# A change to a kernel

A Trainium2 kernel in raw Bass. Each change is traced through the code before it is run; then its result is given, and at the end why.

## The inputs

From the reference program:

~~~python
kernel_name = 'mk_adaln_d1_jaxref_r8_e7e124'
~~~

The reference program's inputs, by name, type and shape:

~~~text
L0_attn_hidden_states: float32 [8, 256, 128]
L0_attn_ln1_g: float32 [128]
L0_attn_ln1_b: float32 [128]
L0_attn_wq: float32 [128, 128]
L0_attn_bq: float32 [128]
L0_attn_wk: float32 [128, 128]
L0_attn_bk: float32 [128]
L0_attn_wv: float32 [128, 128]
L0_attn_bv: float32 [128]
L0_attn_wproj: float32 [128, 128]
L0_attn_bproj: float32 [128]
L0_attn_ln2_g: float32 [128]
L0_attn_ln2_b: float32 [128]
L0_attn_w1: float32 [128, 512]
L0_attn_b1: float32 [512]
L0_attn_w2: float32 [512, 128]
L0_attn_b2: float32 [128]
L0_ffn_Wg: float32 [8, 128, 128]
L0_ffn_Wu: float32 [8, 128, 128]
L0_ffn_Wd: float32 [8, 128, 128]
L0_ffn_Wr: float32 [128, 8]
L0_ffn_temperature: float32 [1]
L0_c: float32 [8, 128]
L0_wmod: float32 [128, 768]
~~~

## The kernel

This version passes the check below. Parts that the changes do not touch are left out, as marked.

~~~python
import struct
from contextlib import ExitStack
import concourse.bass as bass
from concourse import mybir
from concourse.alu_op_type import AluOpType as ALU
F32 = mybir.dt.float32
BF16 = mybir.dt.bfloat16
F32R = mybir.dt.float32r
ACT = mybir.ActivationFunctionType
AX_X = mybir.AxisListType.X
P = 128
B, S, D = 8, 256, 128
TPB = S // P
NT = B * TPB
NH, HD = 16, 8
H2 = NH // 2
WIN = 64
PAD = WIN // 4
LINE = S + 2 * PAD
TERMS = 6
DEEP = 3
ROWS = HD * TERMS
MROWS = ROWS + 2
VC = 2 * HD
FF = 4
E = 8
GT = 4
NG = NT // GT
GW = GT * P
# ... lines 30 to 39 left out
def build(nc, x, wqkvp, w1, w2, wg, wu, wd, wr, temp, c_t, wmod, cols, rows, ident, alpha, vmask,
          earlier, out):
    ctx = ExitStack()
    def sb(name, shape, dt=F32):
        return ctx.enter_context(nc.sbuf_tensor(name, shape, dt))
    def sem(name):
        return ctx.enter_context(nc.semaphore(name))
# ... lines 47 to 50 left out
    def after(s, n):
        return (max(n, 0) if isinstance(n, int) else n) + ahead_by.get(s.name, 0)
# ... lines 53 to 56 left out
    with ctx:
# ... lines 58 to 70 left out
        idf = sb("idf", [P, P])
# ... lines 72 to 91 left out
        x1t = [sb(f"x1t{i}", [P, LINE]) for i in range(2)]
# ... lines 93 to 103 stand in the diff
        ctxn = sb("ctxn", [P, 2, 2, D])
# ... lines 105 to 111 stand in the diff
        rc = [sb(f"rc{i}", [P, NT, E, E]) for i in range(2)]
        rsm = [sb(f"rsm{i}", [P, NT]) for i in range(3)]
        sg = [sb(f"sg{i}", [P, GW]) for i in range(2)]
        acc = sb("acc", [P, GT, D])
        fin = sb("fin", [P, GT, D])
        with ExitStack() as attention:
            vb = [attention.enter_context(nc.sbuf_tensor(f"vb{i}", [P, 2, NH, 2, 2, VC], F32)) for i in range(2)]
# ... lines 119 to 132 stand in the diff
        c_loaded, small_loaded, wa_loaded = sem("c_loaded"), sem("small_loaded"), sem("wa_loaded")
        late_loaded = sem("late_loaded")
        consts = sem("consts")
        consts_pool = sem("consts_pool")
        ones_ready = sem("ones_ready")
# ... lines 138 to 145 left out
        x1t_ready = sem("x1t_ready")
        x1v_ready = sem("x1v_ready")
        qk_done, qk_ready = sem("qk_done"), sem("qk_ready")
# ... lines 149 to 155 stand in the diff
        mt_done, mt_ready = sem("mt_done"), sem("mt_ready")
        mrow_ready = sem("mrow_ready")
        b_done, exp_done = sem("b_done"), sem("exp_done")
        pv_done = sem("pv_done")
        pvs_ready, pt_done = sem("pvs_ready"), sem("pt_done")
        norm_step = sem("norm_step")
        ctx_done, ctxt_ready = sem("ctx_done"), sem("ctxt_ready")
        proj_done, att_ready = sem("proj_done"), sem("att_ready")
# ... lines 164 to 183 left out
        ahead = [att_ready, ctxt_ready, proj_done, ctx_done, norm_step, exp_done, pv_done, pvs_ready, pt_done,
# ... lines 185 to 196 left out
        block = ctx.enter_context(nc.Block())
        def group_normed(b):
            return b - (B - NG + 1) if b >= B - NG + 1 else None
        @block.sync
# ... lines 201 to 206 stand in the diff
                                      (0, 3, 1, parts[:, :, 1, :]),
                                      (3, 2, 1, parts[:, 0:2, 1, :]),
                                      (5, 1, 1, parts[:, 0:1, 1, :])):
                    dst = scr[b, k].rearrange("t p n -> p t n")
                    sp.dma_start(dst[:, t0:t0 + n, :], src).then_inc((q_written, k_written)[k], 16)
            def read_stacks(b):
# ... lines 213 to 219 stand in the diff
                        sp.dma_start(stack[64 * r:64 * r + ROWS], rows_of[:, H2 * r:H2 * r + H2, :]
                                     ).then_inc(stack_ready, 16)
            def write_mrow(b, hf):
                sp.wait_ge(mt_ready, after(mt_ready, 2 * b + hf + 1))
# ... lines 224 to 230 stand in the diff
            sp.dma_start(cts[:], c_t).then_inc(c_loaded, 16)
            sp.dma_start(wms[:], wmod.rearrange("p (c d) -> p c d", c=6)).then_inc(c_loaded, 16)
            for dst, src in ((col, cols), (row, rows.rearrange("o (r d) -> o r d", r=2).broadcast_to([P, 2, D])),
                             (idf, ident)):
                sp.dma_start(dst[:], src).then_inc(small_loaded, 16)
            sp.dma_start(xs[:, 2:NT], x_v[:, 2:NT]).then_inc(x_rest, 16)
            sp.dma_start(wa[:], wqkvp.rearrange("p (c d) -> p c d", c=4)).then_inc(wa_loaded, 16)
# ... lines 238 to 248 stand in the diff
                                 (wgs, wg.rearrange("p (e i) -> p e i", e=E)),
# ... lines 250 to 253 left out
                    sp.dma_start(dst[:], src).then_inc(late_loaded, 16)
# ... lines 255 to 265 stand in the diff
                step(b)
            out_v = out.rearrange("b (k p) d -> p (b k) d", p=P)
            with sp.Fori(0, NG) as g:
                sp.wait_ge(fin_step, after(fin_step, 2 * g + 2))
                apart(sp)
                sp.dma_start(out_v[:, ds(GT * g, GT)], fin[:]).then_inc(out_stored, 16)
            sp.wait_ge(out_stored, after(out_stored, 16 * NG))
        @block.tensor
        def _(pe):
            def keep_busy(n):
                for _ in range(n):
                    pe.matmul(psv[:, S:2 * S], ones[:, 0:P], ones[:], start=True, stop=True)
# ... lines 278 to 280 left out
            def transpose_x(b):
                pe.wait_ge(ln_dve, after(ln_dve, 14 * (b + 1)))
                for k in range(TPB):
                    m = pe.transpose(w0b[:, k * P:(k + 1) * P], x1h[:, k, :], idf[:])
                m.then_inc(xt_done, 1)
            def project_qk(b):
                n = b % 2
                pe.wait_ge(x1t_ready, after(x1t_ready, 2 * (b + 1)))
                pe.matmul(w0b[:, 0:LINE], wa[:, 0, :], x1t[n][:], start=True, stop=True)
                pe.matmul(w1b[:, 0:LINE], wa[:, 1, :], x1t[n][:], start=True, stop=True
                          ).then_inc(qk_done, 1)
            def project_v(b, eo):
                n = b % 2
                pe.wait_ge(x1v_ready, after(x1v_ready, b + 1))
                for sel in range(2):
                    j, at = 2 * eo + sel, 32 * eo + P * sel
# ... lines 297 to 361 stand in the diff
            def gather_context(b):
                pe.wait_ge(norm_step, after(norm_step, 6 * (b + 1)))
                for eo in range(2):
                    for half in range(2):
                        at = 32 * eo + WIN * half
                        dst = w1b[:, at:at + 2 * P].rearrange("p (s q) -> p s q", s=2)[:, :, 0:WIN]
# ... lines 368 to 370 left out
            def project_out(b):
                pe.wait_ge(ctxt_ready, after(ctxt_ready, b + 1))
                for k in range(TPB):
                    m = pe.matmul(w1b[:, k * P:(k + 1) * P], ctxt[:, k * P:(k + 1) * P], wa[:, 3, :],
                                  start=True, stop=True)
# ... lines 376 to 396 stand in the diff
                          ).then_inc(w1_done, 1)
            for s in ahead:
# ... lines 399 to 419 left out
            modulation(7, bk[1])
            pe.wait_ge(qk_ready, after(qk_ready, 4))
            transpose_x(1)
            project_qk(1)
            pe.wait_ge(qk_ready, after(qk_ready, 8))
# ... lines 425 to 507 stand in the diff
            def second(g, c):
                if c == 0 and g:
                    pe.wait_ge(comb_step, after(comb_step, 3 * g - 2))
                pe.wait_ge(gelu_done, after(gelu_done, FF * g + c + 1))
# ... lines 512 to 515 left out
            def turn_normed(g, bank):
                pe.wait_ge(ln3_step, after(ln3_step, 13 * (g + 1)))
                if g < 2:
                    pe.wait_ge(h2t_ready, after(h2t_ready, NG))
                for k in range(GT):
                    m = pe.transpose(bank[:, k * P:(k + 1) * P], xh2[g % 2][:, k, :], idf[:])
                m.then_inc(t3_done, 1)
# ... lines 523 to 549 left out
            for g in range(NG):
                for c in range(FF):
                    if g < NG - 1:
                        first(g + 1, c)
                    second(g, c)
                    if c == 2 and g == NG - 1:
                        router(1)
# ... lines 557 to 563 stand in the diff
            for u in range(E * NG):
# ... lines 565 to 576 left out
        def _(act):
            def copy_mod(b, bank):
                act.wait_ge(mod_done, after(mod_done, b + 1))
                act.activation(modb[:, ds(b, 1), CA, :], bank[:, 0:D], ACT.Identity, bias=1.0).then_inc(mod_ready, 1)
                act.activation(modb[:, ds(b, 1), SA:, :], bank[:, D:4 * D], ACT.Copy).then_inc(mod_ready, 1)
            def copy_xt(b):
# ... lines 583 to 588 stand in the diff
                pads = x1t[n][:].rearrange("p (a c) -> p a c", a=2)
                act.activation(pads[:, 0, 0:PAD], ends[:, 0, :], ACT.Identity, bias=col[:, LN1B:LN1B + 1],
                               scale=col[:, LN1G:LN1G + 1])
                act.activation(pads[:, 1, LINE // 2 - PAD:], ends[:, 1, :], ACT.Identity,
                               bias=col[:, LN1B:LN1B + 1], scale=col[:, LN1G:LN1G + 1]).then_inc(x1t_ready, 1)
# ... lines 594 to 601 stand in the diff
                               ).then_inc(qk_ready, 1)
                act.activation(qk[:, 1, :], w1b[:, 0:LINE], ACT.Identity, bias=col[:, BK:BK + 1]
                               ).then_inc(qk_ready, 1)
                act.activation(parts[:, 0, 1, :], w1b[:, 0:LINE], ACT.Identity, bias=col[:, BK:BK + 1]
                               ).then_inc(qk_ready, 1)
            def copy_v(b):
                n = b % 2
                act.wait_ge(v_done, after(v_done, 2 * (b + 1)))
                act.wait_ge(pv_done, after(pv_done, 4 * (b - 1)))
                for eo in range(2):
                    for half in range(2):
                        p = slice(WIN * half, WIN * half + WIN)
# ... lines 614 to 629 stand in the diff
                act.activation(ctxt[:], w1b[:, PAD:PAD + S], ACT.Identity, bias=col[:, BV:BV + 1]
                               ).then_inc(ctxt_ready, 1)
            def copy_pv(b, eo):
                act.wait_ge(pv_done, after(pv_done, 4 * b + 2 * eo + 2))
                act.wait_ge(pt_done, after(pt_done, 2 * b + eo))
# ... lines 635 to 641 stand in the diff
            copy_mod(0, bk[0])
            copy_mod(1, bk[1])
            act.wait_ge(modt_done, after(modt_done, 1))
            act.activation(modt[:, 0, :], w0b[:, 0:B], ACT.Copy).then_inc(modt_ready, 1)
            act.activation(modt[:, 1, :], w0b[:, B:2 * B], ACT.Identity, bias=1.0).then_inc(modt_ready, 1)
# ... lines 647 to 651 left out
            copy_xt(0)
            copy_qk(0)
            copy_mod(5, bk[5])
            copy_mod(6, bk[0])
            copy_xt(1)
# ... lines 657 to 698 stand in the diff
            def copy_h3t(g, bank):
                act.wait_ge(t3_done, after(t3_done, g + 1))
                for j in range(2):
                    b = 2 * g + j
                    for dst in (h3t[:, S * b:S * (b + 1)], h3part[:, S * b:S * (b + 1)]):
                        act.activation(dst, bank[:, S * j:S * (j + 1)], ACT.Identity, bias=modt[:, 0, b:b + 1],
                                       scale=modt[:, 1, b:b + 1]).then_inc(h3t_ready, 1)
# ... lines 706 to 709 left out
            def silu(u, e):
                act.wait_ge(gate_done, after(gate_done, u + 1))
                act.wait_ge(hh_ready, after(hh_ready, u - 1))
                act.activation(sg[e % 2][:], bk[e % 2][:], ACT.Silu).then_inc(silu_done, 1)
            for g in range(NG):
                for c in range(FF):
                    act.wait_ge(w1_done, after(w1_done, FF * g + c + 1))
                    act.wait_ge(w2_done, after(w2_done, FF * (g - 1) + c + 1))
                    act.activation(gt[:, c, :], bk[2 + c][:], ACT.Gelu, bias=col[:, B1 + c:B1 + c + 1]
                                   ).then_inc(gelu_done, 1)
                    if g == 0 and c == 3:
                        act.wait_ge(late_loaded, after(late_loaded, 128))
                        weight_part(0)
# ... lines 723 to 733 stand in the diff
                for dst, factor in ((2, -1.0 / 0.1), (3, -1.0 / 0.3)) if j else ((1, -1.0),):
                    act.activation(rt[dst][:, tiles], rt[0][:, tiles], ACT.Exp, scale=factor).then_inc(rt_exp, 1)
# ... lines 736 to 753 left out
        def _(pool):
# ... lines 755 to 758 left out
            def first_root_x(b):
                pool.wait_ge(ln_dve, after(ln_dve, 14 * b + 5))
                root(rs[:, 0:TPB], ve[:, 0:TPB], TPB, ln_pool)
            def norm_x(b):
# ... lines 763 to 772 left out
            def second_root_x(b):
                pool.wait_ge(ln_dve, after(ln_dve, 14 * b + 12))
                root(rs[:, 0:TPB], ve[:, 0:TPB], TPB, ln_pool)
            def root_tokens(g):
                pool.wait_ge(ln2_step, after(ln2_step, 9 * (g + 1)))
                root(rs[:, 0:GT], ve[:, 0:GT], GT, ln2_root)
            def copy_x1v(b):
                n = b % 2
                pool.wait_ge(x1t_ready, after(x1t_ready, 2 * (b + 1)))
# ... lines 782 to 788 stand in the diff
                pool.tensor_copy(high, src).then_inc(mp_step, 1)
                pool.wait_ge(mp_step, after(mp_step, 4 * b + 2 * hf + 1))
                pool.tensor_tensor(low, src, high, ALU.subtract).then_inc(mp_step, 1)
# ... lines 792 to 795 left out
            pool.memset(vb[0][:], 0.0).then_inc(consts_pool, 1)
            pool.memset(vb[1][:], 0.0).then_inc(consts_pool, 1)
# ... lines 798 to 803 left out
            norm_x(1)
            second_root_x(1)
            copy_x1v(0)
            first_root_x(2)
# ... lines 808 to 834 stand in the diff
                pool.wait_ge(h3t_ready, after(h3t_ready, 4 * (g + 1)))
                tokens = slice(GW * g, GW * (g + 1))
# ... lines 837 to 871 left out
        def _(dve):
# ... lines 873 to 882 left out
            def ln_a(b):
                stats(lambda k: xs[:, ds(TPB * b + k, 1), :], ln_dve, 14 * b, TPB, st, mv, ve[:, 0:TPB])
            def ln_b(b):
                dve.wait_ge(ln_pool, after(ln_pool, 5 * b + 1))
                for k in range(TPB):
                    standard(xh[:, k, :], xs[:, ds(TPB * b + k, 1), :], mv[:, k, 0:1], rs[:, k:k + 1]
                             ).then_inc(ln_dve, 1)
            def ln_c(b):
                dve.wait_ge(ln_dve, after(ln_dve, 14 * b + 7))
                dve.wait_ge(ln_pool, after(ln_pool, 5 * b + 3))
                stats(lambda k: h1[:, k, :], ln_dve, 14 * b + 7, TPB, st, mv, ve[:, 0:TPB])
            def ln_d(b):
                dve.wait_ge(ln_pool, after(ln_pool, 5 * b + 5))
                dve.wait_ge(xt_done, after(xt_done, b))
                for k in range(TPB):
                    standard(x1h[:, k, :], h1[:, k, :], mv[:, k, 0:1], rs[:, k:k + 1]).then_inc(ln_dve, 1)
            def spread_sc(b0, n):
                dve.tensor_copy(scb[:, b0:b0 + n, :],
# ... lines 901 to 906 stand in the diff
                else:
                    dve.wait_ge(parts_step, after(parts_step, 3 * b + 1))
# ... lines 909 to 923 stand in the diff
                sums = pst[:].rearrange("p (h f v) -> p h f v", h=NH, v=VC)
                dve.wait_ge(norm_step, after(norm_step, base))
                dve.reciprocal(rsum[:], sums[:, :, :, HD]).then_inc(norm_step, 1)
                dve.wait_ge(norm_step, after(norm_step, base + 1))
                dve.tensor_tensor(fac[:], rsum[:], alph[:, eo:eo + 1, :].broadcast_to([P, NH, 2]), ALU.mult
                                  ).then_inc(norm_step, 1)
                dve.wait_ge(norm_step, after(norm_step, base + 2))
                dve.wait_ge(ctx_done, after(ctx_done, b))
                dst = ctxn[:, eo, :, :].rearrange("p f (h d) -> p h f d", d=HD)
# ... lines 933 to 941 left out
            def ln2_stats(g):
                dve.wait_ge(att_ready, after(att_ready, 2 * (g + 1)))
                stats(lambda k: res[:, GT * g + k, :], ln2_step, 9 * g, GT, st, mv, ve[:, 0:GT])
# ... lines 945 to 964 left out
# ... lines 965 to 971 stand in the diff
# ... lines 972 to 1000 left out
            ln_a(2)
            ln_b(2)
            cut_qk(1, 0)
            cut_qk(1, 1)
# ... lines 1005 to 1059 stand in the diff
            gate(GB)
            def combine(g):
                dve.wait_ge(w2_done, after(w2_done, FF * (g + 1)))
# ... lines 1063 to 1093 left out
            def route(part, step):
                t0, t1 = ROUTED[part]
# ... lines 1096 to 1166 left out
            def accumulate(g, e, beside=range(0)):
# ... lines 1168 to 1172 left out
                for k in range(GT):
                    src, w = bk[4 + e % 2][:, k * P:(k + 1) * P], rt[2][:, ds(GT * g + k, 1), e]
# ... lines 1175 to 1214 left out
def downs_after(u):
    first = E * (NG - 1)
# ... lines 1217 to 1221 left out
ROUTED = ((0, NT // 2), (NT // 2, NT))
# ... lines 1223 to 1236 left out
    for sel in range(2):
        for eo in range(2):
# ... lines 1239 to 1271 left out
~~~

## The check

Each version is built for the chip and then run in the instruction-level simulator with its race detector on. The run must end, and the outputs must be finite and agree with the reference within bounds. A version can fail by a data race, a semaphore race, a deadlock, NaN or inf, wrong values, a read of memory that it has not written, or a refusal by the build. The simulator fills memory that was never written with NaN and refuses most reads of bytes that still belong to an earlier tile.

## Change 1, to the kernel above

~~~diff
--- before.py
+++ after.py
@@ -93,11 +93,10 @@
         x1v = [sb(f"x1v{i}", [P, LINE]) for i in range(2)]
         qk = sb("qk", [P, 2, LINE])
         qkr = sb("qkr", [P, 2, LINE])
-        parts = sb("parts", [P, 3, 2, LINE], BF16)
         nm = sb("nm", [P, 8, H2])
         mp = sb("mp", [P, 2, 2, 2, H2], BF16)
-        mt = sb("mt", [4 * H2, S], BF16)
-        prob = [sb(f"prob{i}", [P, H2, 2, WIN]) for i in range(2)]
+        mt = [sb(f"mt{i}", [4 * H2, S], BF16) for i in range(2)]
+        prob = sb("prob", [P, 2, H2, 2, WIN])
         pvs = sb("pvs", [P, 4, P])
         rsum = sb("rsum", [P, NH, 2])
         fac = sb("fac", [P, NH, 2])
@@ -105,7 +104,6 @@
         ctxt = sb("ctxt", [P, S])
         xh2 = [sb(f"xh2{i}", [P, GT, D]) for i in range(2)]
         h2t = sb("h2t", [P, NT * P])
-        gt = sb("gt", [P, FF, GW])
         resb = sb("resb", [P, GT, D])
         comb = sb("comb", [P, GT, D])
         rt = [sb(f"rt{i}", [P, NT, E]) for i in range(5)]
@@ -119,14 +117,18 @@
             qst = [[attention.enter_context(nc.sbuf_tensor(f"qst{i}{eo}", [P, H2, LINE], BF16)) for eo in range(2)]
                    for i in range(DEEP)]
             kst = [attention.enter_context(nc.sbuf_tensor(f"kst{i}", [P, H2, LINE], BF16)) for i in range(DEEP)]
+            parts_of = [attention.enter_context(nc.sbuf_tensor(f"parts{i}", [P, 3, 2, LINE], BF16)) for i in range(2)]
+        gt = sb("gt", [P, FF, GW])
         wpart = sb("wpart", [P, 2, E, P], F32R)
         wrest = sb("wrest", [P, 2, E, P], F32R)
         h3part = sb("h3part", [P, NT * P], F32R)
         h3rest = sb("h3rest", [P, NT * P], F32R)
         h3t = sb("h3t", [P, NT * P])
         hh = [sb(f"hh{i}", [P, GW]) for i in range(E)]
-        bk = [ctx.enter_context(nc.psum_tensor(f"bank{i}", [P, 512], F32)) for i in range(8)]
-        psa, psb, (psv, pst), (w0b, w1b) = bk[0:2], bk[2:4], bk[4:6], bk[6:8]
+        psa, psb = [ctx.enter_context(nc.psum_tensor(f"pair{i}", [P, 2, 512], F32)) for i in range(2)]
+        bk = [pair[:, i, :] for pair in (psa, psb) for i in range(2)]
+        bk += [ctx.enter_context(nc.psum_tensor(f"bank{i}", [P, 512], F32)) for i in range(4, 8)]
+        (psv, pst), (w0b, w1b) = bk[4:6], bk[6:8]
         scr = nc.dram_tensor("stack_scratch", [B, 2, TERMS, P, LINE], BF16, kind="Internal").ap()
         waits_met = sem("waits_met")
         x_first, x_rest = sem("x_first"), sem("x_rest")
@@ -149,7 +151,6 @@
         parts_step = sem("parts_step")
         q_written, k_written = sem("q_written"), sem("k_written")
         stack_ready = sem("stack_ready")
-        odd_ready = sem("odd_ready")
         v_done, v_ready = sem("v_done"), sem("v_ready")
         a_done, max_done = sem("a_done"), sem("max_done")
         mp_step = sem("mp_step")
@@ -201,6 +202,7 @@
         def _(sp):
             def write_parts(b):
                 sp.wait_ge(parts_step, after(parts_step, 3 * (b + 1)))
+                parts = parts_of[b % 2]
                 for t0, n, k, src in ((0, 3, 0, parts[:, 0:1, 0, :].broadcast_to([P, 3, LINE])),
                                       (3, 2, 0, parts[:, 1:2, 0, :].broadcast_to([P, 2, LINE])),
                                       (5, 1, 0, parts[:, 2:3, 0, :]),
@@ -213,7 +215,8 @@
                 n = b % DEEP
                 if b >= DEEP:
                     sp.wait_ge(b_done, after(b_done, 8 * (b - DEEP + 1)))
-                for k, stack, written in ((0, qst[n][0], q_written), (1, kst[n], k_written)):
+                for k, stack, written in ((0, qst[n][0], q_written), (1, kst[n], k_written),
+                                          (0, qst[n][1], q_written)):
                     sp.wait_ge(written, after(written, 48 * (b + 1)))
                     rows_of = scr[b, k].rearrange("t (d h) n -> (t d) h n", h=NH)
                     for r in range(2):
@@ -224,7 +227,7 @@
                 for par in range(2):
                     for part in range(2):
                         r, at = 64 * par + ROWS + part, 16 * part + 8 * par
-                        sp.dma_start(qst[b % DEEP][hf][r:r + 1, :, 32 * hf:32 * hf + S], mt[at:at + 8, :]
+                        sp.dma_start(qst[b % DEEP][hf][r:r + 1, :, 32 * hf:32 * hf + S], mt[hf][at:at + 8, :]
                                      ).then_inc(mrow_ready, 16)
             x_v = x.rearrange("p (t d) -> p t d", t=NT)
             sp.dma_start(xs[:, 0:2], x_v[:, 0:2]).then_inc(x_first, 16)
@@ -238,11 +241,12 @@
             for dst, src in ((alph, alpha), (vmsk, vmask)):
                 sp.dma_start(dst[:], src).then_inc(small_loaded, 16)
             write_parts(0)
-            sp.wait_ge(ones_ready, after(ones_ready, 3 * DEEP))
+            sp.wait_ge(ones_ready, after(ones_ready, 2 * DEEP))
             read_stacks(0)
             write_parts(1)
+            read_stacks(1)
             write_mrow(0, 0)
-            read_stacks(1)
+            write_parts(2)
             def load_late():
                 for dst, src in ((w1s, w1.rearrange("p (c d) -> p c d", c=FF)),
                                  (w2s, w2.rearrange("p (c d) -> p c d", c=FF)),
@@ -255,11 +259,11 @@
             def step(b):
                 write_mrow(b, 1)
                 if b + 2 < B:
-                    write_parts(b + 2)
+                    read_stacks(b + 2)
                 if b + 1 < B:
                     write_mrow(b + 1, 0)
-                if b + 2 < B:
-                    read_stacks(b + 2)
+                if b + 3 < B:
+                    write_parts(b + 3)
                 if b == B - 2:
                     load_late()
             for b in range(B):
@@ -297,65 +301,61 @@
                     m = pe.matmul(w0b[:, j * P:(j + 1) * P], x1v[n][:, at:at + P], wa[:, 2, :],
                                   start=True, stop=True)
                 m.then_inc(v_done, 1)
-            def spans(g):
-                eo, par, sel = g // 4, g // 2 % 2, g % 2
-                return par, [(half, 32 * (4 * sel + 2 * half + eo)) for half in range(2)]
-            def scores_a(b, g):
-                if g == 0:
-                    pe.wait_ge(stack_ready, after(stack_ready, 64 * (b + 1)))
-                    pe.wait_ge(mt_ready, after(mt_ready, 2 * b))
-                else:
-                    pe.wait_ge(max_done, after(max_done, 8 * b + g - 1))
-                if g == 4:
-                    pe.wait_ge(odd_ready, after(odd_ready, 2 * (b + 1)))
-                par, halves = spans(g)
-                eo, n = g // 4, b % DEEP
-                rows_ = slice(64 * par, 64 * par + ROWS)
+            def spans(eo, sel):
+                return [(half, 32 * (4 * sel + 2 * half + eo)) for half in range(2)]
+            def scores_a(b, pair):
+                if pair == 0:
+                    pe.wait_ge(stack_ready, after(stack_ready, 96 * (b + 1)))
+                pe.wait_ge(max_done, after(max_done, 4 * b + pair))
+                eo, sel, n = pair // 2, pair % 2, b % DEEP
                 for h2 in range(H2):
-                    for half, at in halves:
-                        m = pe.matmul(psa[g % 2][WIN * half:WIN * half + WIN, WIN * h2:WIN * h2 + WIN],
-                                      qst[n][eo][rows_, h2, at:at + WIN], kst[n][rows_, h2, at:at + WIN],
-                                      start=True, stop=True)
-                m.then_inc(a_done, 1)
-            def scores_b(b, g):
-                if g % 4 == 0:
-                    pe.wait_ge(mrow_ready, after(mrow_ready, 128 * b + 64 * (g // 4 + 1)))
-                if g:
-                    pe.wait_ge(exp_done, after(exp_done, 8 * b + g - 1))
-                par, halves = spans(g)
-                bank, eo, n = psb[g % 2], g // 4, b % DEEP
-                rows_ = slice(64 * par, 64 * par + MROWS)
+                    for half, at in spans(eo, sel):
+                        for par in range(2):
+                            rows_ = slice(64 * par, 64 * par + ROWS)
+                            m = pe.matmul(psa[WIN * half:WIN * half + WIN, par, WIN * h2:WIN * h2 + WIN],
+                                          qst[n][eo][rows_, h2, at:at + WIN], kst[n][rows_, h2, at:at + WIN],
+                                          start=True, stop=True)
+                            if h2 == H2 - 1 and half == 1:
+                                m.then_inc(a_done, 1)
+            def scores_b(b, pair):
+                eo, sel, n = pair // 2, pair % 2, b % DEEP
+                if sel == 0:
+                    pe.wait_ge(mrow_ready, after(mrow_ready, 64 * (2 * b + eo + 1)))
+                pe.wait_ge(exp_done, after(exp_done, 4 * b + pair))
                 for h2 in range(H2):
-                    for half, at in halves:
-                        m = pe.matmul(bank[WIN * half:WIN * half + WIN, WIN * h2:WIN * h2 + WIN],
-                                      kst[n][rows_, h2, at:at + WIN], qst[n][eo][rows_, h2, at:at + WIN],
-                                      start=True, stop=True)
-                m.then_inc(b_done, 1)
-            def transpose_m(b, hf, bank):
+                    for half, at in spans(eo, sel):
+                        for par in range(2):
+                            rows_ = slice(64 * par, 64 * par + MROWS)
+                            m = pe.matmul(psb[WIN * half:WIN * half + WIN, par, WIN * h2:WIN * h2 + WIN],
+                                          kst[n][rows_, h2, at:at + WIN], qst[n][eo][rows_, h2, at:at + WIN],
+                                          start=True, stop=True)
+                            if h2 == H2 - 1 and half == 1:
+                                m.then_inc(b_done, 1)
+            def transpose_m(b, hf):
                 pe.wait_ge(mp_step, after(mp_step, 4 * b + 2 * hf + 2))
+                pe.wait_ge(norm_step, after(norm_step, 3 * (2 * b + hf - 1)))
                 for sel in range(2):
-                    m = pe.transpose(bank[0:32, 64 * sel:64 * sel + 64].bitcast(BF16),
+                    m = pe.transpose(pst[0:32, 64 * sel:64 * sel + 64].bitcast(BF16),
                                      mp[:, sel].rearrange("p c a h -> p (c a h)"), idb[:])
                 m.then_inc(mt_done, 1)
-            def probs_v(b, gp):
-                n = b % 2
-                pe.wait_ge(exp_done, after(exp_done, 8 * b + 2 * gp + 2))
-                if gp == 0:
+            def probs_v(b, pair):
+                eo, sel, n = pair // 2, pair % 2, b % 2
+                pe.wait_ge(exp_done, after(exp_done, 4 * b + pair + 1))
+                if pair == 0:
                     pe.wait_ge(v_ready, after(v_ready, 4 * (b + 1)))
-                eo, par = gp // 2, gp % 2
-                if par == 0:
+                if sel == 0:
                     pe.wait_ge(pvs_ready, after(pvs_ready, 2 * b + eo))
-                for hg in range(2):
-                    for sel in range(2):
+                for par in range(2):
+                    for hg in range(2):
                         for ct in range(4):
                             h2, at = 4 * hg + ct, S * par + P * hg + WIN * sel
                             m = pe.matmul(psv[32 * ct:32 * ct + 32, at:at + WIN],
-                                          vb[n][:, eo, H2 * par + h2, sel, :, :], prob[par][:, h2, sel, :],
+                                          vb[n][:, eo, H2 * par + h2, sel, :, :], prob[:, par, h2, sel, :],
                                           start=True, stop=True)
                 m.then_inc(pv_done, 1)
             def turn_sums(b, eo):
                 pe.wait_ge(pvs_ready, after(pvs_ready, 2 * b + eo + 1))
-                pe.wait_ge(norm_step, after(norm_step, 3 * (2 * b + eo)))
+                pe.wait_ge(mt_ready, after(mt_ready, 2 * b + eo + 2 + (0 if b < B - 1 else -1)))
                 for k in range(4):
                     m = pe.transpose(pst[:, k * P:(k + 1) * P], pvs[:, k, :], idf[:])
                 m.then_inc(pt_done, 1)
@@ -376,21 +376,19 @@
                 m.then_inc(proj_done, 1)
             def turn_tokens(g):
                 pe.wait_ge(xh2_ready, after(xh2_ready, g + 1))
-                if g == 0:
-                    pe.wait_ge(mt_ready, after(mt_ready, 2 * B))
-                elif g == 1:
-                    pe.wait_ge(max_done, after(max_done, 8 * B))
+                if g < 2:
+                    pe.wait_ge(max_done, after(max_done, 4 * B))
                 else:
                     pe.wait_ge(h2t_ready, after(h2t_ready, g - 1))
                 for k in range(GT):
-                    m = pe.transpose(psa[g % 2][:, k * P:(k + 1) * P], xh2[g % 2][:, k, :], idf[:])
+                    m = pe.transpose(bk[g % 2][:, k * P:(k + 1) * P], xh2[g % 2][:, k, :], idf[:])
                 m.then_inc(t2_done, 1)
             def first(g, c):
                 pe.wait_ge(h2t_ready, after(h2t_ready, g + 1))
                 if g:
                     pe.wait_ge(gelu_done, after(gelu_done, FF * (g - 1) + c + 1))
                 elif c < 2:
-                    pe.wait_ge(exp_done, after(exp_done, 8 * B))
+                    pe.wait_ge(exp_done, after(exp_done, 4 * B))
                 elif c == 2:
                     pe.wait_ge(norm_step, after(norm_step, 6 * B))
                 pe.matmul(bk[2 + c][:], w1s[:, c, :], h2t[:, GW * g:GW * (g + 1)], start=True, stop=True
@@ -425,83 +423,70 @@
             project_v(0, 0)
             project_v(0, 1)
             pe.wait_ge(mod_ready, after(mod_ready, 2 * B))
-            for g in range(5):
-                scores_a(0, g)
-            transpose_m(0, 0, w1b)
+            for pair in range(2):
+                scores_a(0, pair)
             pe.wait_ge(v_ready, after(v_ready, 4))
             transpose_x(2)
-            for g in range(5, 8):
-                scores_a(0, g)
-            keep_busy(6)
-            scores_b(0, 0)
-            scores_b(0, 1)
-            pe.wait_ge(mt_ready, after(mt_ready, 1))
+            scores_a(0, 2)
             project_qk(2)
-            def step(b):
-                ahead, prep = b + 1 < B, b + 3 < B
-                def a(g):
+            transpose_m(0, 0)
+            scores_a(0, 3)
+            keep_busy(8)
+            pe.wait_ge(qk_ready, after(qk_ready, 12))
+            transpose_x(3)
+            def half_step(b, eo):
+                ahead, prep, later = b + 1 < B, b + 3 < B, b + 4 < B
+                if eo == 0:
+                    transpose_m(b, 1)
+                elif ahead:
+                    transpose_m(b + 1, 0)
+                scores_b(b, 2 * eo)
+                if ahead:
+                    scores_a(b + 1, 2 * eo)
+                if eo == 0:
+                    if prep:
+                        pe.wait_ge(att_ready, after(att_ready, b - 1))
+                        project_qk(b + 3)
+                    if not ahead:
+                        turn_tokens(0)
+                    if b:
+                        turn_sums(b - 1, 1)
+                else:
                     if ahead:
-                        scores_a(b + 1, g)
-                scores_b(b, 2)
-                pe.wait_ge(max_done, after(max_done, 8 * (b + 1)))
-                transpose_m(b, 1, psa[0])
-                probs_v(b, 0)
-                scores_b(b, 3)
-                a(0)
-                if b + 2 < B:
-                    pe.wait_ge(qk_ready, after(qk_ready, 4 * (b + 3)))
-                if b:
-                    gather_context(b - 1)
+                        if prep:
+                            pe.wait_ge(qk_ready, after(qk_ready, 4 * (b + 4)))
+                        project_v(b + 1, 0)
+                        project_v(b + 1, 1)
+                    if b:
+                        project_out(b - 1)
+                    if not ahead:
+                        turn_tokens(1)
+                    turn_sums(b, 0)
+                if b or eo:
+                    keep_busy(3)
+                probs_v(b, 2 * eo)
+                scores_b(b, 2 * eo + 1)
                 if ahead:
-                    project_v(b + 1, 0)
-                    project_v(b + 1, 1)
-                else:
-                    turn_tokens(0)
-                a(1)
-                probs_v(b, 1)
-                if b:
-                    project_out(b - 1)
-                scores_b(b, 4)
-                a(2)
-                scores_b(b, 5)
-                a(3)
-                turn_sums(b, 0)
-                if ahead:
-                    keep_busy(3)
-                if prep:
+                    scores_a(b + 1, 2 * eo + 1)
+                if eo == 0:
+                    if b:
+                        if prep:
+                            pe.wait_ge(qk_ready, after(qk_ready, 4 * (b + 4)))
+                        gather_context(b - 1)
+                elif later:
                     pe.wait_ge(v_ready, after(v_ready, 4 * (b + 2)))
-                    transpose_x(b + 3)
-                a(4)
-                pe.wait_ge(att_ready, after(att_ready, b))
-                if ahead:
-                    transpose_m(b + 1, 0, w1b)
-                else:
-                    turn_tokens(1)
-                probs_v(b, 2)
-                scores_b(b, 6)
-                a(5)
-                if prep:
-                    pe.wait_ge(mt_ready, after(mt_ready, 2 * b + 3))
-                    project_qk(b + 3)
-                scores_b(b, 7)
-                a(6)
-                if not ahead:
+                    transpose_x(b + 4)
+                elif not ahead:
                     turn_tokens(2)
-                probs_v(b, 3)
-                if ahead:
-                    scores_b(b + 1, 0)
-                else:
-                    pe.wait_ge(late_loaded, after(late_loaded, 128))
-                    first(0, 0)
-                a(7)
-                turn_sums(b, 1)
-                if ahead:
-                    keep_busy(3)
-                    scores_b(b + 1, 1)
-                else:
-                    first(0, 1)
+                probs_v(b, 2 * eo + 1)
             for b in range(B):
-                step(b)
+                for eo in range(2):
+                    half_step(b, eo)
+            pe.wait_ge(late_loaded, after(late_loaded, 128))
+            first(0, 0)
+            turn_sums(B - 1, 1)
+            first(0, 1)
+            pe.wait_ge(att_ready, after(att_ready, B - 1))
             gather_context(B - 1)
             first(0, 2)
             project_out(B - 1)
@@ -557,7 +542,7 @@
                 if g == 0:
                     turn_tokens(NG - 1)
                 elif g < NG - 1:
-                    turn_normed(g - 1, psa[g - 1])
+                    turn_normed(g - 1, bk[g - 1])
                 if g == 2:
                     router(0)
             pe.wait_ge(wrest_ready, after(wrest_ready, PIECES))
@@ -583,6 +568,7 @@
                 n = b % 2
                 act.wait_ge(xt_done, after(xt_done, b + 1))
                 act.wait_ge(qk_done, after(qk_done, b - 1))
+                act.wait_ge(x1v_ready, after(x1v_ready, b - 1))
                 act.activation(x1t[n][:, PAD:PAD + S], w0b[:, 0:S], ACT.Identity, bias=col[:, LN1B:LN1B + 1],
                                scale=col[:, LN1G:LN1G + 1]).then_inc(x1t_ready, 1)
                 ends = w0b[:, 0:2 * (S - PAD)].rearrange("p (a c) -> p a c", a=2)[:, :, 0:PAD]
@@ -594,8 +580,9 @@
             def copy_qk(b):
                 act.wait_ge(qk_done, after(qk_done, b + 1))
                 act.wait_ge(parts_step, after(parts_step, 3 * b))
-                act.wait_ge(q_written, after(q_written, 48 * b))
-                act.wait_ge(k_written, after(k_written, 48 * b))
+                act.wait_ge(q_written, after(q_written, 48 * (b - 1)))
+                act.wait_ge(k_written, after(k_written, 48 * (b - 1)))
+                parts = parts_of[b % 2]
                 act.activation(qk[:, 0, :], w0b[:, 0:LINE], ACT.Identity, bias=bqs[:], scale=SCALE
                                ).then_inc(qk_ready, 1)
                 act.activation(parts[:, 0, 0, :], w0b[:, 0:LINE], ACT.Identity, bias=bqs[:], scale=SCALE
@@ -614,16 +601,11 @@
                         src = w0b[p, 2 * P * eo:2 * P * (eo + 1)].rearrange("p (s h d) -> p s h d", s=2, d=HD)
                         dst = vb[n][p, eo, :, :, half, 0:HD].rearrange("p h s d -> p s h d")
                         act.activation(dst, src, ACT.Copy).then_inc(v_ready, 1)
-            def exp(b, g):
-                act.wait_ge(b_done, after(b_done, 8 * b + g + 1))
-                act.wait_ge(pv_done, after(pv_done, 4 * b + g // 2 - 1))
-                act.activation(prob[g // 2 % 2][:, :, g % 2, :], psb[g % 2][:].rearrange("p (h q) -> p h q", h=H2),
+            def exp(b, pair):
+                act.wait_ge(b_done, after(b_done, 8 * b + 2 * pair + 2))
+                act.wait_ge(pv_done, after(pv_done, 4 * b + pair - 1))
+                act.activation(prob[:, :, :, pair % 2, :], psb[:].rearrange("p a (h q) -> p a h q", h=H2),
                                ACT.Exp).then_inc(exp_done, 1)
-            def copy_odd(b, half):
-                act.wait_ge(stack_ready, after(stack_ready, 64 * (b + 1)))
-                heads = slice(H2 // 2 * half, H2 // 2 * (half + 1))
-                even, odd = [qst[b % DEEP][eo][0:64 + ROWS, heads, LINE - S:LINE] for eo in range(2)]
-                act.activation(odd, even, ACT.Copy).then_inc(odd_ready, 1)
             def copy_ctxt(b):
                 act.wait_ge(ctx_done, after(ctx_done, b + 1))
                 act.wait_ge(proj_done, after(proj_done, b))
@@ -635,7 +617,7 @@
                 act.activation(pvs[:], psv[:].rearrange("p (k q) -> p k q", q=P), ACT.Copy).then_inc(pvs_ready, 1)
             def copy_h2t(g):
                 act.wait_ge(t2_done, after(t2_done, g + 1))
-                act.activation(h2t[:, GW * g:GW * (g + 1)], psa[g % 2][:], ACT.Identity,
+                act.activation(h2t[:, GW * g:GW * (g + 1)], bk[g % 2][:], ACT.Identity,
                                bias=col[:, LN2B:LN2B + 1], scale=col[:, LN2G:LN2G + 1]).then_inc(h2t_ready, 1)
             act.wait_ge(c_loaded, after(c_loaded, 32))
             act.activation(sce[:, 0, :], cts[:], ACT.Exp, scale=-1.0).then_inc(sc_exp, 1)
@@ -657,42 +639,31 @@
             copy_qk(1)
             copy_mod(7, bk[1])
             copy_v(0)
-            copy_odd(0, 0)
-            copy_odd(0, 1)
             copy_xt(2)
-            exp(0, 0)
-            exp(0, 1)
             copy_qk(2)
+            copy_xt(3)
             def step(b):
-                ahead, prep = b + 1 < B, b + 3 < B
-                exp(b, 2)
+                ahead, prep, later = b + 1 < B, b + 3 < B, b + 4 < B
+                exp(b, 0)
+                if prep:
+                    copy_qk(b + 3)
+                if not ahead:
+                    copy_h2t(0)
+                exp(b, 1)
                 if b:
                     copy_ctxt(b - 1)
-                exp(b, 3)
-                if not ahead:
-                    copy_h2t(0)
                 copy_pv(b, 0)
-                if ahead:
-                    copy_odd(b + 1, 0)
-                exp(b, 4)
+                exp(b, 2)
                 if ahead:
                     copy_v(b + 1)
-                    copy_odd(b + 1, 1)
-                exp(b, 5)
-                if prep:
-                    copy_xt(b + 3)
-                if not ahead:
+                else:
                     copy_h2t(1)
-                exp(b, 6)
-                exp(b, 7)
-                copy_pv(b, 1)
+                exp(b, 3)
+                if later:
+                    copy_xt(b + 4)
                 if not ahead:
                     copy_h2t(2)
-                else:
-                    exp(b + 1, 0)
-                    exp(b + 1, 1)
-                if prep:
-                    copy_qk(b + 3)
+                copy_pv(b, 1)
             for b in range(B):
                 step(b)
             copy_ctxt(B - 1)
@@ -723,11 +694,11 @@
                     if g == 1 and c > 0:
                         weight_part(c)
                     if g == 3 and c == 3:
-                        copy_h3t(1, psa[1])
+                        copy_h3t(1, bk[1])
                     if g == 1 and c == 1:
                         copy_h2t(NG - 1)
                 if g == 2:
-                    copy_h3t(0, psa[0])
+                    copy_h3t(0, bk[0])
             def routing_exps(part, j):
                 tiles = slice(*ROUTED[part])
                 act.wait_ge(rt_step, after(rt_step, RT_ALL * part + (RT_DIST if j else 1)))
@@ -782,7 +753,7 @@
                 pool.wait_ge(v_done, after(v_done, 2 * (b - 1)))
                 pool.tensor_copy(x1v[n][:, PAD:PAD + S], x1t[n][:, PAD:PAD + S]).then_inc(x1v_ready, 1)
             def cut_m(b, hf):
-                pool.wait_ge(max_done, after(max_done, 8 * b + 4 * hf + 4))
+                pool.wait_ge(max_done, after(max_done, 4 * b + 2 * hf + 2))
                 pool.wait_ge(mt_done, after(mt_done, 2 * b + hf))
                 src = nm[:, 4 * hf:4 * hf + 4, :].rearrange("p (a s) h -> p s a h", a=2)
                 high, low = mp[:, :, 0], mp[:, :, 1]
@@ -808,27 +779,29 @@
             norm_x(2)
             second_root_x(2)
             copy_x1v(1)
-            cut_m(0, 0)
             first_root_x(3)
             norm_x(3)
+            cut_m(0, 0)
+            second_root_x(3)
             cut_m(0, 1)
-            second_root_x(3)
-            copy_x1v(2)
+            first_root_x(4)
+            norm_x(4)
             def step(b):
                 group = group_normed(b)
+                if b + 2 < B:
+                    copy_x1v(b + 2)
                 if b + 4 < B:
-                    first_root_x(b + 4)
+                    second_root_x(b + 4)
+                if group is not None:
+                    root_tokens(group)
                 if b + 1 < B:
                     cut_m(b + 1, 0)
-                if group is not None:
-                    root_tokens(group)
-                if b + 4 < B:
-                    norm_x(b + 4)
-                    second_root_x(b + 4)
+                if b + 5 < B:
+                    first_root_x(b + 5)
                 if b + 1 < B:
                     cut_m(b + 1, 1)
-                if b + 3 < B:
-                    copy_x1v(b + 3)
+                if b + 5 < B:
+                    norm_x(b + 5)
             for b in range(B):
                 step(b)
             def token_rest(g):
@@ -901,6 +874,7 @@
                                 sce[:, 3, b0:b0 + n].rearrange("p (b o) -> p b o", o=1).broadcast_to([P, n, P])
                                 ).then_inc(scb_ready, 1)
             def cut_qk(b, half):
+                parts = parts_of[b % 2]
                 if half == 0:
                     dve.wait_ge(qk_ready, after(qk_ready, 4 * (b + 1)))
                     dve.tensor_tensor(qkr[:], qk[:], parts[:, 0], ALU.subtract).then_inc(parts_step, 1)
@@ -909,15 +883,17 @@
                     dve.tensor_copy(parts[:, 1], qkr[:]).then_inc(parts_step, 1)
                     dve.wait_ge(parts_step, after(parts_step, 3 * b + 2))
                     dve.tensor_tensor(parts[:, 2], qkr[:], parts[:, 1], ALU.subtract).then_inc(parts_step, 1)
-            def maxima(b, g):
-                dve.wait_ge(a_done, after(a_done, 8 * b + g + 1))
-                dve.wait_ge(mp_step, after(mp_step, 4 * (b - 1) + 2 * (g // 4) + 2))
-                dve.tensor_reduce(nm[:, g, :], psa[g % 2][:].rearrange("p (h k) -> p h k", h=H2), AX_X, ALU.max,
+            def maxima(b, pair):
+                dve.wait_ge(a_done, after(a_done, 8 * b + 2 * pair + 2))
+                eo, sel = pair // 2, pair % 2
+                dve.wait_ge(mp_step, after(mp_step, 4 * (b - 1) + 2 * eo + 2))
+                groups = nm[:, 4 * eo:4 * eo + 4, :].rearrange("p (a s) h -> p a s h", a=2)[:, :, sel, :]
+                dve.tensor_reduce(groups, psa[:].rearrange("p a (h k) -> p a h k", h=H2), AX_X, ALU.max,
                                   negate=True).then_inc(max_done, 1)
             def copy_mt(b, hf):
                 dve.wait_ge(mt_done, after(mt_done, 2 * b + hf + 1))
-                dve.wait_ge(mrow_ready, after(mrow_ready, 64 * (2 * b + hf)))
-                dve.tensor_copy(mt[:], (psa[0] if hf else w1b)[0:32, 0:128].bitcast(BF16)).then_inc(mt_ready, 1)
+                dve.wait_ge(mrow_ready, after(mrow_ready, 64 * (2 * b + hf - 1)))
+                dve.tensor_copy(mt[hf][:], pst[0:32, 0:128].bitcast(BF16)).then_inc(mt_ready, 1)
             def normalise(b, eo):
                 dve.wait_ge(pt_done, after(pt_done, 2 * b + eo + 1))
                 base = 6 * b + 3 * eo
@@ -965,7 +941,6 @@
             for n in range(DEEP):
                 for par in range(2):
                     dve.memset(kst[n][64 * par + 32:64 * par + 64].bitcast(F32), TWO_ONES).then_inc(ones_ready, 1)
-                dve.memset(qst[n][0][32:64].bitcast(F32), 0.0).then_inc(ones_ready, 1)
             dve.wait_ge(sc_exp, after(sc_exp, 1))
             dve.tensor_scalar(sce[:, 1, :], sce[:, 0, :], 1.0, None, ALU.add).then_inc(sc_step, 1)
             dve.wait_ge(sc_step, after(sc_step, 1))
@@ -1005,55 +980,56 @@
             ln_c(2)
             ln_d(2)
             ln_a(3)
-            for g in range(5):
-                maxima(0, g)
+            maxima(0, 0)
+            ln_b(3)
+            maxima(0, 1)
+            ln_c(3)
+            maxima(0, 2)
             copy_mt(0, 0)
-            ln_b(3)
-            for g in range(5, 8):
-                maxima(0, g)
-            ln_c(3)
+            ln_d(3)
+            maxima(0, 3)
+            ln_a(4)
             cut_qk(2, 0)
             cut_qk(2, 1)
-            ln_d(3)
+            ln_b(4)
             def step(b):
-                ahead, prep, norm, group = b + 1 < B, b + 3 < B, b + 4 < B, group_normed(b)
-                def maxima_next(g):
-                    if ahead:
-                        maxima(b + 1, g)
+                ahead, prep, group = b + 1 < B, b + 3 < B, group_normed(b)
                 copy_mt(b, 1)
-                maxima_next(0)
-                maxima_next(1)
+                if ahead:
+                    maxima(b + 1, 0)
+                if b:
+                    normalise(b - 1, 1)
+                if b + 4 < B:
+                    ln_c(b + 4)
+                if ahead:
+                    maxima(b + 1, 1)
+                if b + 4 < B:
+                    ln_d(b + 4)
+                if group is not None:
+                    ln2_stats(group)
+                if prep:
+                    cut_qk(b + 3, 0)
+                if ahead:
+                    copy_mt(b + 1, 0)
+                    maxima(b + 1, 2)
+                normalise(b, 0)
+                if prep:
+                    cut_qk(b + 3, 1)
                 if b:
                     attention_out(b - 1)
-                if norm:
-                    ln_a(b + 4)
-                if group is not None:
-                    ln2_stats(group)
-                maxima_next(2)
-                if norm:
-                    ln_b(b + 4)
-                maxima_next(3)
-                normalise(b, 0)
-                if ahead:
-                    copy_mt(b + 1, 0)
-                maxima_next(4)
                 if group is not None:
                     normed_tokens(group)
-                maxima_next(5)
-                if not ahead:
+                if b + 5 < B:
+                    ln_a(b + 5)
+                if ahead:
+                    maxima(b + 1, 3)
+                else:
                     gate(GA)
-                if norm:
-                    ln_c(b + 4)
-                maxima_next(6)
-                maxima_next(7)
-                normalise(b, 1)
-                if norm:
-                    ln_d(b + 4)
-                if prep:
-                    cut_qk(b + 3, 0)
-                    cut_qk(b + 3, 1)
+                if b + 5 < B:
+                    ln_b(b + 5)
             for b in range(B):
                 step(b)
+            normalise(B - 1, 1)
             attention_out(B - 1)
             ln2_stats(NG - 1)
             normed_tokens(NG - 1)
~~~

### Trace

**1. Hunks in order.**
- SBUF: `parts` becomes two buffers in the attention scope. `mt` becomes two buffers, `prob` one tile, and `gt` moves behind the attention scope.
- PSUM: `psa` and `psb` become two-bank pairs (banks 0-1 and 2-3). `bk[0:4]` are views of them.
- `odd_ready` and `copy_odd` go. `read_stacks` now also loads `qst[n][1]`, so it adds 96 instead of 64 to `stack_ready`.
- SP order: `read_stacks(1)` precedes `write_mrow(0, 0)`, and `step` is reordered.
- PE: `scores_a` and `scores_b` work on pairs. `transpose_m` now writes `pst` (bank 5) and waits on `norm_step`. `turn_sums` loses its `norm_step` wait and gains one on `mt_ready`. The step becomes `half_step`.
- ACT: `exp` handles pairs, and `copy_xt` and `copy_qk` get new waits. Pool: new order. DVE: `maxima` handles pairs, `copy_mt` reads `pst`, new order, and the `qst` memset is removed.

**2. SBUF.** The attention scope holds vb 16384 + qst 27648 + kst 13824 + parts 6912 = 64768 bytes. The overlay holds gt 8192 + wpart and wrest 16384 + three h3 tiles 24576 + hh 16384 = 65536. Formerly the larger side was 57856, with `gt` 8192 and `parts` 3456 outside it. The total falls even with 512 more for `mt`, so space closes. `gt` lies over `vb[0]`; its first write waits for `w1_done`, and the first such matmul follows every `probs_v` on PE.

**3. Removed memset.** Does a matmul read unwritten rows 50..63 of `qst`? Score rows are `64 * par` plus 48 or 50. Rows 0..47 and 64..111 come from `read_stacks`, and 48, 49, 112, 113 from `write_mrow`. Only the removed `copy_odd` read across the gap. `ones_ready` now counts 2 per `n`, 6 = `2 * DEEP`. Closed.

**4. Pair shapes and counts.** Each pair increments `a_done` twice, 8 per `b`; `maxima` waits `8 * b + 2 * pair + 2`. `b_done` goes the same way, and `read_stacks` still waits for 8 per block. `max_done` and `exp_done` become 4 per block, and the printed users agree. The two row tiles (`par` 0 and 1) write different banks, as the Trainium skill's PSUM page requires for row tiles that access PSUM at the same time. `nm` through `"p (a s) h -> p s a h"` and the new `groups` view agree: group 4·eo + 2·par + sel. These are sound.

**5. `stack_ready`.** Can `scores_a(0, 0)`, waiting for 96, be met by a mixture? SP issues `read_stacks(0)`, `write_parts(1)`, `read_stacks(1)`. The last waits only for `q_written` and `k_written` at 96 and so on, which come through `cut_qk(1)`. Twelve DMAs then raise one semaphore, and PE waits for the first six. The Trainium skill's DMA page says completion is not FIFO per issuing engine and warns of two in-flight transfers sharing a semaphore. Formerly `write_mrow(0, 0)` stood between them and waited for `mt_ready` 1, which follows the scores. This is a possible semaphore race.

**6. `mrow_ready`.** `copy_mt(0, 1)` now waits for `64 * (2b + hf - 1)` = 0, so `write_mrow(0, 1)` can be issued before the four DMAs of `write_mrow(0, 0)` land, while `scores_b(0, 0)` waits for 64. The same kind of possible mixture.

**7. `pst` sharing on PE, by hand.** `normalise(b, eo)` has `base = 6 * b + 3 * eo` and brings `norm_step` to base + 3, since `gather_context(b)` waits for `6 * (b + 1)` after two halves. It begins with `dve.wait_ge(pt_done, after(pt_done, 2 * b + eo + 1))`, and `pt_done` comes from `turn_sums`.

`transpose_m(b, hf)` waits `norm_step` at `3 * (2 * b + hf - 1)`:
- (0, 0): −3, clipped to 0.
- (0, 1): 0.
- (1, 0): 3.
- (1, 1): 6.

PE order is: prologue `transpose_m(0, 0)`; `half_step(0, 0)`: `transpose_m(0, 1)`, scores, no `turn_sums` because `if b:` is false, `probs_v`; `half_step(0, 1)`: first `transpose_m(1, 0)`, and only later `turn_sums(0, 0)`.

**8. Does `transpose_m(1, 0)` ever start?** It needs `norm_step` 3, the end of `normalise(0, 0)`. That needs `pt_done` 1 from `turn_sums(0, 0)`. That instruction stands later on the same PE queue, behind the wait. PE waits for DVE, and DVE waits for work that PE has not reached.

Could the offset in `after` give slack? `norm_step` is in `ahead`, and the lines that fill `ahead_by` are left out. But `normalise` itself waits `after(norm_step, base + 1)` for its own reciprocal, and `gather_context` uses 6(b+1) for its data. With slack these would guard nothing, so the offset must be a common start value. The removed `turn_sums` wait `3 * (2 * b + eo)` used the same scale: 3 meant `normalise(0, 0)` done.

Could DVE be past it another way? DVE step 0 runs `copy_mt(0, 1)`, `maxima(1, 0)`, `maxima(1, 1)`, then `copy_mt(1, 0)`, which waits for `mt_done` 3 from the very `transpose_m(1, 0)`, and only after it `normalise(0, 0)`. DVE is held there too. The cycle is closed twice.

**9. The counterpart wait.** `turn_sums(0, 0)` waits `mt_ready` 2, although `transpose_m(1, 0)` before it needs `copy_mt(1, 0)`, count 3, to have read `pst`. That would be an unordered overwrite of bank 5, but PE never gets there. Both formulas fit an order with `turn_sums(b, 0)` before `transpose_m(b + 1, 0)`, which is not the order written.

**10. Last trip.** `transpose_m(7, 1)` waits for 42, the end of `normalise(6, 1)`, whose `turn_sums(6, 1)` stands later in `half_step(7, 0)`. The misfit is the same throughout, not a boundary case.

**11. Weighing.** The mixtures in steps 5 and 6 depend on DMA timing, though they come earlier in the run and a detector may name them first. The cycle in step 8 needs no schedule: PE stops at `transpose_m(1, 0)` and DVE at `copy_mt(1, 0)`. The forecast is a deadlock in block 0, with a semaphore race as the lesser alternative.

Verdict before the run: it deadlocks (chance of passing: 3 in 100).

### Result

The version failed with a semaphore race.

~~~text
SemaphoreRace: SP (I-108) increments semaphore 136:mrow_ready from 64 to 80 and is not ordered after PE (I-545)'s wait for it >= 64, which can be met by SP (I-96) (incremented it to 16), SP (I-97) (incremented it to 32), SP (I-98) (incremented it to 48), SP (I-99) (incremented it to 64) and also by SP (I-97) (incremented it to 32), SP (I-98) (incremented it to 48), SP (I-99) (incremented it to 64) and this update: on hardware the wait may pass after either.
~~~

## Trying a fix

Step 6 found it: PE (I-545) waits for `mrow_ready` 64, and SP (I-108), from `write_mrow(0, 1)`, can replace (I-96)'s 16. SP must await earlier rows, keeping both `mt` buffers. A `stack_ready` wait is added for step 5, and steps 7 to 9's `pst` waits are mended too.

~~~diff
--- before.py
+++ after.py
@@ -214,4 +214,5 @@
             def read_stacks(b):
                 n = b % DEEP
+                sp.wait_ge(stack_ready, after(stack_ready, 96 * b))
                 if b >= DEEP:
                     sp.wait_ge(b_done, after(b_done, 8 * (b - DEEP + 1)))
@@ -225,4 +226,5 @@
             def write_mrow(b, hf):
                 sp.wait_ge(mt_ready, after(mt_ready, 2 * b + hf + 1))
+                sp.wait_ge(mrow_ready, after(mrow_ready, 64 * (2 * b + hf)))
                 for par in range(2):
                     for part in range(2):
@@ -334,5 +336,6 @@
             def transpose_m(b, hf):
                 pe.wait_ge(mp_step, after(mp_step, 4 * b + 2 * hf + 2))
-                pe.wait_ge(norm_step, after(norm_step, 3 * (2 * b + hf - 1)))
+                pe.wait_ge(mt_ready, after(mt_ready, 2 * b + hf))
+                pe.wait_ge(norm_step, after(norm_step, 3 * (2 * b + hf - 2)))
                 for sel in range(2):
                     m = pe.transpose(pst[0:32, 64 * sel:64 * sel + 64].bitcast(BF16),
@@ -356,5 +359,6 @@
             def turn_sums(b, eo):
                 pe.wait_ge(pvs_ready, after(pvs_ready, 2 * b + eo + 1))
-                pe.wait_ge(mt_ready, after(mt_ready, 2 * b + eo + 2 + (0 if b < B - 1 else -1)))
+                pe.wait_ge(mt_ready, after(mt_ready, min(2 * b + eo + 3, 2 * B)))
+                pe.wait_ge(norm_step, after(norm_step, 3 * (2 * b + eo)))
                 for k in range(4):
                     m = pe.transpose(pst[:, k * P:(k + 1) * P], pvs[:, k, :], idf[:])
~~~

SP now issues each group of `mrow_ready` and `stack_ready` DMAs after the earlier groups' full counts. For `pst`, PE keeps its order, which matches DVE: `transpose_m(1, 0)` needs only `mt_ready` 2, and `turn_sums(0, 0)` needs `mt_ready` 3. The last two turns wait for 16, and `norm_step` guards successive turns. No cycle appears over the printed steps. The left-out lines and the orderings of `w1b` that rest on DVE order remain the risk. Chance of passing: 80 in 100.

The patched version passed the check.

The pass confirms that the patch closes the reported race; it was not run on a chip. It cures it and keeps both `mt` buffers, but SP no longer overlaps successive batches on `mrow_ready`. The forecast's "needs only `mt_ready` 2" is false: `transpose_m(1, 0)` also waits for `mp_step` 6. No run tested the `stack_ready` and `pst` hunks alone, so those are not proven.

## Why change 1 failed

The rule, from the Trainium skill's DMA page: DMAs in flight on one semaphore can fill each other's count. An uncounted increment is safe when ordered after the wait or after the increments it counted. Before the change, `copy_mt` waited for `64 * (2 * b + hf)`, so all earlier rows had landed.

On a chip, PE could read rows of negated maxima not yet written, so harm is possible there; not run.

The trace in hindsight. Step 6 had the reported pair. Step 11 went wrong: it ranked the mixtures below the cycle because they "depend on DMA timing". The check looks for missing order between increment and wait, which the code already settles; only the damage depends on timing. PE meets this wait in `half_step(0, 0)`, before the blocked `transpose_m(1, 0)` that opens `half_step(0, 1)`, so the race comes first.

The deadlock of steps 7 and 8 recounts correctly: `3 * (2 * 1 + 0 - 1)` is 3, while `turn_sums(0, 0)` stands behind it. No run showed it. The patched version lacks it, since `- 2` makes that wait 0.

Step 5's mixture on `stack_ready` stands earlier on PE and on SP than the reported one, yet the message names only `mrow_ready`, so the run does not bear step 5 out. SP's wait for `96 * b` in the patched version would rule it out in any case.

Step 9 says that both formulas fit another order, but the `- 1` of the last block does not: `turn_sums(7, 0)` waits for `mt_ready` 15, while `transpose_m(7, 1)`, count 16, stands before it in `half_step(7, 0)`.

To carry over. When a change relaxes a wait so that a second batch of DMAs may be issued before the first has landed on the same semaphore, check whether a wait for the first batch's total can be met by a mixture. Rank such a missing order by where it stands in the run, ahead of a deadlock that lies later.
